# A change to a kernel

A Trainium2 kernel in raw Bass. Each change is traced through the code before it is run; then its result is given, and at the end why.

## The inputs

From the reference program:

~~~python
kernel_name = 'mk_macaron_d1_jaxref_r8_867f2d'
_drawn_inputs = setup_inputs
def setup_inputs(seed: int=0):
    np.random.seed(seed)
    _w = jnp.asarray
    def _L0_attn_setup():
        import jax, jax.numpy as jnp
        import numpy as np
        B, L, D = (2, 256, 128)
        H, HD = (16, 64)
        LD = 32
        key = jax.random.key(seed)
        ks = jax.random.split(key, 6)
        s = lambda fan_in: 1.0 / np.sqrt(fan_in)
        x_bld = jax.random.normal(ks[0], (B, L, D), dtype=jnp.float32)
        Wq = jax.random.normal(ks[1], (D, H, HD), dtype=jnp.float32) * s(D)
        Wkv_down = jax.random.normal(ks[2], (D, LD), dtype=jnp.float32) * s(D)
        Wk_up = jax.random.normal(ks[3], (LD, H, HD), dtype=jnp.float32) * s(LD)
        Wv_up = jax.random.normal(ks[4], (LD, H, HD), dtype=jnp.float32) * s(LD)
        Wout = jax.random.normal(ks[5], (H, HD, D), dtype=jnp.float32) * s(H * HD)
        return {'x_bld': x_bld, 'Wq': Wq, 'Wkv_down': Wkv_down, 'Wk_up': Wk_up, 'Wv_up': Wv_up, 'Wout': Wout}
    _L0_attn_in = _L0_attn_setup()
    def _L0_ffn_setup():
        import jax, jax.numpy as jnp
        import numpy as np
        INT4_QMAX = 7.0
        def simulate_quantize_int4(w):
            scale = jnp.max(jnp.abs(w)) / INT4_QMAX
            q = jnp.clip(jnp.round(w / scale), -8.0, 7.0)
            return q * scale
        key = jax.random.key(seed)
        k_x, k_w, k_bias, k_a, k_b = jax.random.split(key, 5)
        d_in, features, rank = (128, 128, 16)
        x = jax.random.normal(k_x, (4, 1024, d_in), dtype=jnp.float32)
        kernel = jax.random.normal(k_w, (d_in, features), dtype=jnp.float32)
        bias = jax.random.normal(k_bias, (features,), dtype=jnp.float32)
        a = jax.random.normal(k_a, (d_in, rank), dtype=jnp.float32) * (1.0 / np.sqrt(d_in))
        b = jax.random.normal(k_b, (rank, features), dtype=jnp.float32) * 0.01
        return {'x': x, 'kernel': kernel, 'bias': bias, 'a': a, 'b': b}
    _L0_ffn_in = _L0_ffn_setup()
    _d = {'L0_attn_x_bld': _L0_attn_in['x_bld'], 'L0_attn_Wq': _L0_attn_in['Wq'], 'L0_attn_Wkv_down': _L0_attn_in['Wkv_down'], 'L0_attn_Wk_up': _L0_attn_in['Wk_up'], 'L0_attn_Wv_up': _L0_attn_in['Wv_up'], 'L0_attn_Wout': _L0_attn_in['Wout'], 'L0_ffn_kernel': _L0_ffn_in['kernel'], 'L0_ffn_bias': _L0_ffn_in['bias'], 'L0_ffn_a': _L0_ffn_in['a'], 'L0_ffn_b': _L0_ffn_in['b']}
    _x0 = _d['L0_attn_x_bld']
    _d['L0_attn_x_bld'] = jax.random.normal(jax.random.fold_in(jax.random.key(seed), 1), (16, 512, 128), dtype=_x0.dtype)
    del _x0
    return _d
def setup_inputs(seed=0):
    import zlib
    import numpy as np
    out = dict(_drawn_inputs(seed))
    spreads = {}
    factors = {'L0_ffn_a': 8.0, 'L0_ffn_b': 8.0}
    for name, (base, spread) in spreads.items():
        noise = np.random.default_rng([zlib.crc32(name.encode()), seed]).standard_normal(out[name].shape)
        drawn = base * np.exp(spread * noise) if base else spread * noise
        out[name] = jnp.asarray(drawn.astype(out[name].dtype))
    for name, factor in factors.items():
        out[name] = (out[name] * factor).astype(out[name].dtype)
    return out
~~~

## The kernel

This version passes the check below. Parts that the changes do not touch are left out, as marked.

~~~python
from contextlib import ExitStack
import concourse.bass as bass
from concourse import mybir
F32 = mybir.dt.float32
F32R = mybir.dt.float32r
ALU = mybir.AluOpType
ACT = mybir.ActivationFunctionType
AX = mybir.AxisListType
P = 128
B, L, D = 16, 512, 128
H, HD, LD = 16, 64, 32
RANK = 16
TT = L // P
HG = P // LD
G = H // HG
# ... lines 16 to 18 left out
KS = 3 * LD
QUINT = 5
MASK_ROWS = -(-P // QUINT)
STEP_BITS = 26
# ... lines 23 to 28 stand in the diff
HALF = H // 2
RING = 3
# ... lines 31 to 34 left out
A_ORDER = ([(0, u) for u in HALF_UNITS] + [(1, u) for u in HALF_UNITS[:A_DELAY]] + [(0, None)]
           + [(1, u) for u in HALF_UNITS[A_DELAY:]] + [(1, None)])
A_UNITS = len(A_ORDER)
MAX_T = [A_ORDER.index((half, None)) for half in range(2)]
LAST_OF_HALF = [max(v for v, (of, u) in enumerate(A_ORDER) if of == half and u) for half in range(2)]
T_UNITS = 3
STEPS = G * TT
SHARED = [L // (L - P * j) for j in range(TT)]
SHARED = [n - n % 2 if n > 1 else 1 for n in SHARED]
GROUP_SCORES = sum(HG // n for n in SHARED)
SCORES = G * GROUP_SCORES
DMA = 16
Q_DMAS = 3 * HG
def wait_batch(eng, sem, t, off, per, k):
    if isinstance(t, int):
        if t * per + off * per + k > 0:
            eng.wait_ge(sem, t * per + off * per + k)
    else:
# ... lines 53 to 69 stand in the diff
    with ctx:
        def sb(name, shape, dt=F32):
            return ctx.enter_context(nc.sbuf_tensor(name, shape, dt))
        def sem(name):
            return ctx.enter_context(nc.semaphore(name))
        x_tiles = x.rearrange("b (i p) d -> b p i d", p=P)
        out_tiles = out.rearrange("b (i p) d -> b p i d", p=P)
        wq_in = sb("wq_in", [P, H * HD])
        wk_in = sb("wk_in", [LD, H * HD])
        wv_in = sb("wv_in", [LD, H * HD])
        wout_in = sb("wout_in", [P, H // 2, D])
        wkv3 = sb("wkv3", [P, 3, LD])
        ffn_in = sb("ffn_in", [P, D])
        a_in = sb("a_in", [P, RANK])
        b_in = sb("b_in", [RANK, D])
        half_bias = sb("half_bias", [P, D])
        identity = sb("identity", [P, P])
        ones = sb("ones", [P, P])
        neg_half = sb("neg_half", [P, TT])
        group_ones = sb("group_ones", [P, G, LD])
        wq_t = sb("wq_t", [P, H // 2, D])
        wk_t = sb("wk_t", [P, H // 2, LD])
        wv_t = sb("wv_t", [P, H // 2, LD])
        a_t = sb("a_t", [RANK, P])
        w_query = sb("w_query", [P, H // 2, 2, LD])
        w_out = sb("w_out", [P, G, D])
        w_ffn = sb("w_ffn", [P, D])
        absmax = sb("absmax", [P, 4])
        quant = sb("quant", [P, 2, D])
        x_in = sb("x_in", [P, 2, TT, D])
        xb = sb("xb", [P, TT, D])
        x1 = sb("x1", [P, 2, TT, D])
        x1_back = sb("x1_back", [P, TT, D])
        x2 = sb("x2", [P, TT, D])
        x2b = sb("x2b", [P, TT, D])
        x3 = sb("x3", [P, TT, D])
        f_stats = sb("f_stats", [P, 2, TT, 6])
        f_mv = sb("f_mv", [P, 2, TT, 2])
        f_var = sb("f_var", [P, 2, TT])
        f_rstd = sb("f_rstd", [P, 2, TT])
        f_shift = sb("f_shift", [P, 2, TT])
        t_stats = sb("t_stats", [P, TT, 6])
        t_mv = sb("t_mv", [P, TT, 2])
        t_var = sb("t_var", [P, TT])
        t_rstd = sb("t_rstd", [P, TT])
        t_shift = sb("t_shift", [P, 2, TT])
        xn = sb("xn", [P, TT, D])
        xn_t = sb("xn_t", [P, L])
        xn3 = sb("xn3", [P, TT, D])
        xn3_t = sb("xn3_t", [P, L])
        q_high = sb("q_high", [P, G, L], F32R)
        q_low = sb("q_low", [P, G, L], F32R)
        lat_staged = sb("lat_staged", [P, TT, LD])
        keys_staged = sb("keys_staged", [KS, L], F32R)
        q_stack = [sb(f"q_stack{i}", [KM, H, L], F32R) for i in range(2)]
        keys = [sb(f"keys{i}", [KM, KEY_BLOCKS, P], F32R) for i in range(2)]
# ... lines 126 to 129 left out
        probs = [sb(f"probs{i}", [P, HG, L]) for i in range(BUFS)]
        den = sb("den", [P, L])
        den_inv = sb("den_inv", [P, L])
# ... lines 133 to 140 stand in the diff
        w_loaded = sem("w_loaded")
        const_made = sem("const_made")
        w_pe = sem("w_pe")
        w_dve = sem("w_dve")
        w_chain = sem("w_chain")
        x_loaded = [sem("x_loaded0"), sem("x_loaded1")]
        xb_made = sem("xb_made")
        f_dve = sem("f_dve")
        f_moments = sem("f_moments")
        f_pool = sem("f_pool")
        f_rstd_made = sem("f_rstd_made")
        f_normed = sem("f_normed")
        f_full = sem("f_full")
        f_free = sem("f_free")
# ... lines 155 to 157 left out
        x1_loaded = sem("x1_loaded")
        q_stacked = [sem("q_stacked0"), sem("q_stacked1")]
        keys_landed = sem("keys_landed")
        lat_landed = sem("lat_landed")
        a_full = sem("a_full")
# ... lines 163 to 169 stand in the diff
        p_ready = sem("p_ready")
        pv_done = sem("pv_done")
        y_full = sem("y_full")
        y_free = sem("y_free")
        den_free = sem("den_free")
        den_made = sem("den_made")
        y_normed = sem("y_normed")
        t_dve = sem("t_dve")
        t_moments = sem("t_moments")
        t_pool = sem("t_pool")
        t_rstd_made = sem("t_rstd_made")
        x2b_made = sem("x2b_made")
        t_normed = sem("t_normed")
        t_full = sem("t_full")
        t_free = sem("t_free")
        out_stored = sem("out_stored")
        waits_passed = sem("waits_passed")
        def wait_batch_alone(eng, sem, t, off, per, k):
            wait_batch(eng, sem, t, off, per, k)
            eng.sem_inc(waits_passed, 1)
# ... lines 190 to 192 left out
        def is_first(t):
            return isinstance(t, int) and t == -2
        def front_bank(t, u):
            own = (score0, score1, y_bank, den_bank)
            return own[u - 3] if is_first(t) and 3 <= u < 3 + G else aux
# ... lines 198 to 203 stand in the diff
            sp.dma_start(x_in[:, 0], x_tiles[0]).then_inc(x_loaded[0], DMA)
            for dst, src in (
                (ffn_in[:], ffn_w), (a_in[:], ffn_a), (b_in[:], ffn_b),
# ... lines 207 to 225 stand in the diff
                    wait_batch_alone(sp, a_free, t, 1 - half, A_UNITS, MAX_T[half] + 1)
                    dst = q_stack[(1 + half + par) % 2][KC:KM, half * HALF:(half + 1) * HALF, :]
                    sp.dma_start(dst.rearrange("o h (i q) -> o (h i) q", q=P).bitcast(F32),
# ... lines 229 to 243 left out
                if prep:
                    wait_batch_alone(sp, f_free, t, 2, F_UNITS, 2)
                    sp.dma_start(out_tiles[t + 2], x1[:, par]).then_inc(x1_saved[par], DMA)
# ... lines 247 to 258 stand in the diff
                    place_max(0)
                if end:
# ... lines 261 to 271 stand in the diff
            for saved in x1_saved:
                sp.wait_ge(saved, DMA * B // 2)
        @block.gpsimd
        def _(pool):
# ... lines 276 to 280 left out
            nc.gpsimd.affine_select(out=identity[:], in_=identity[:], compare_op=ALU.not_equal, fill=1.0, base=0,
                                    pattern=[[-1, P]], channel_multiplier=1).then_inc(const_made, 1)
            for g in range(G):
                nc.gpsimd.memset(group_ones[:, g, g::G], 1.0).then_inc(const_made, 1)
# ... lines 285 to 311 stand in the diff
                    wait_batch_alone(pool, moments, t, off, per, per)
                    nc.gpsimd.tensor_scalar(var, mv[:, :, 1], EPS, None, ALU.add).then_inc(chain, 1)
                    nc.gpsimd.tensor_scalar(shift[:, 0], mv[:, :, 0], -1.0, None, ALU.mult).then_inc(chain, 1)
# ... lines 315 to 323 left out
                def scale_y(g):
                    wait_batch(pool, den_made, t, -1, TT + G, TT + 1 + g)
                    if g == 0:
                        wait_batch(pool, y_free, t, -1, G, G)
                    nc.gpsimd.tensor_tensor(y_norm[:, g, :], y_sb[:, g, :], y_norm[:, g, :], ALU.mult).then_inc(y_normed, 1)
# ... lines 329 to 335 stand in the diff
                        scale_and_bias(f_moments, 2, 2, f_mv[:, 1], f_var[:, 1], f_rstd[:, 1], f_shift,
                                       f_pool, 4, f_rstd_made)
# ... lines 338 to 346 left out
                    if attend:
                        n = min(P, L)
                        wait_batch_alone(pool, exp_done, t, 0, SCORES, score_unit(s, HG - 1) + 1)
# ... lines 350 to 359 stand in the diff
                                                ALU.add).then_inc(x2b_made, 1)
# ... lines 361 to 366 stand in the diff
                    n, heads = L - P * (s % TT), SHARED[s % TT]
                    if e % heads:
                        return
                    u = score_unit(s, e)
                    wait_batch(act, s_full, t, 0, SCORES, u + 1)
                    if e == 0:
                        wait_batch(act, pv_done, t, 0, STEPS, s - BUFS + 1)
                    nc.scalar.activation(probs[s % BUFS][:, e:e + heads, 0:n],
                                         scores[u % 2][:, 0:heads * n].rearrange("p (e q) -> p e q", e=heads),
                                         ACT.Exp).then_inc(exp_done, 1)
# ... lines 377 to 380 left out
                def normalise(dst, src, rstd, shift, tiles):
                    for i in tiles:
                        last = nc.scalar.activation(dst[:, i, :], src[:, i, :], ACT.Identity, bias=shift[:, 1, i:i + 1],
# ... lines 384 to 403 stand in the diff
                    if prep and s - 1 in FRONT_AT:
                        u = FRONT_AT.index(s - 1)
                        wait_batch(act, f_full, t, 2, F_UNITS, u + 1)
# ... lines 407 to 411 left out
                        elif u == 3 + G:
                            wait_batch(act, keys_landed, t, 2, DMA, 0)
                            nc.scalar.activation(keys_staged[:], front_bank(t, u)[0:KS, :], ACT.Copy).then_inc(kh_made, 1)
                        elif u == 4 + G:
# ... lines 416 to 421 stand in the diff
                        normalise(xn3, x2, t_rstd, t_shift, range(TT // 2, TT)).then_inc(t_normed, 1)
                    if attend:
# ... lines 424 to 426 left out
                    if s >= LAG and (s - LAG + 1) % TT == 0 and attend:
# ... lines 428 to 433 stand in the diff
            pe.wait_ge(ffn_loaded, 4 * DMA)
            pe.wait_ge(const_made, 5 + G)
# ... lines 436 to 461 stand in the diff
                    g, j = divmod(s, TT)
                    n, heads = L - P * j, SHARED[j]
# ... lines 464 to 469 stand in the diff
                    for i in range(heads):
                        last = nc.tensor.matmul(scores[u % 2][:, i * n:(i + 1) * n], keys[par][:, PLAIN_BLOCK[j], :],
# ... lines 472 to 493 left out
                def max_unit(v):
                    half, unit = A_ORDER[v]
                    off, bank = 1, ring[v % RING]
                    if v == MAX_T[1]:
                        off = 0
                    wait_batch(pe, a_free, t, off, A_UNITS, v - RING + 1)
                    if unit is None:
                        wait_batch(pe, max_made, t, off, 2, half + 1)
                        nc.tensor.transpose(bank[0:MAX_TILES, 0:P], maxima[:, half * MAX_TILES:(half + 1) * MAX_TILES],
                                            identity[:]).then_inc(a_full, 1)
                        return
                    if v in (0, MAX_T[0] - A_DELAY):
                        wait_batch(pe, q_stacked[half], t, 1, Q_DMAS * DMA, Q_DMAS * DMA)
# ... lines 507 to 513 stand in the diff
                            blocks = slice(DIAG_BLOCK[0], DIAG_BLOCK[0] + 1)
                        elif j == 1:
                            blocks = slice(PLAIN_BLOCK[0], DIAG_BLOCK[1] + 1, DIAG_BLOCK[1] - PLAIN_BLOCK[0])
                        elif j == 2:
                            blocks = slice(DIAG_BLOCK[2], PLAIN_BLOCK[1] + 1)
                        else:
                            blocks = slice(PLAIN_BLOCK[0], DIAG_BLOCK[3] + 1)
                        n = P * (j + 1)
                        last = nc.tensor.matmul(bank[:, col:col + n], q_stack[1 - par][0:KC, half * HALF + h, j * P:(j + 1) * P],
                                                keys[1 - par][0:KC, blocks, :], start=True, stop=True)
                        col += n
                    last.then_inc(a_full, 1)
# ... lines 526 to 570 left out
                def tail_unit(u):
                    tail_waits(u)
                    if u == 1:
                        wait_batch(pe, t_normed, t, -1, 1, 1)
                        for i in range(TT):
                            last = nc.tensor.transpose(aux[:, i * P:(i + 1) * P], xn3[:, i, :], identity[:])
                    else:
                        for i in range(TT):
                            last = nc.tensor.matmul(aux[:, i * D:(i + 1) * D], xn3_t[:, i * P:(i + 1) * P], w_ffn[:],
                                                    start=True, stop=True)
# ... lines 581 to 590 stand in the diff
                    if attend:
# ... lines 592 to 611 left out
                    if s == TAIL_AT[0]:
                        for i in range(TT):
                            if end:
                                project_out(i)
# ... lines 616 to 621 stand in the diff
            dve.wait_ge(ffn_loaded, 4 * DMA)
            nc.vector.tensor_scalar(half_bias[:], half_bias[:], 0.5, None, ALU.mult).then_inc(w_dve, 1)
# ... lines 624 to 637 left out
            dve.wait_ge(w_pe, 1)
            nc.vector.tensor_copy(a_t[:], score0[0:RANK, 0:P])
# ... lines 640 to 650 stand in the diff
            link(nc.vector.tensor_scalar(quant[:, 1], quant[:, 0], -ROUND, QMAX, ALU.add, ALU.min))
            link(nc.vector.tensor_scalar(quant[:, 0], quant[:, 1], -QMAX - 1.0, absmax[:, 3:4], ALU.max, ALU.mult))
            link(nc.vector.tensor_tensor(quant[:, 1], score0[:, 0:D], quant[:, 0], ALU.add))
            nc.vector.tensor_scalar(w_ffn[:], quant[:, 1], 0.5, None, ALU.mult).then_inc(w_dve, 1)
            dve.wait_ge(f_rstd_made, 1)
            for i in range(TT):
# ... lines 657 to 671 stand in the diff
                    for i in range(TT):
                        last = nc.vector.bn_stats(stats[:, i, :], src[:, i, :])
                    last.then_inc(chain, 1)
                def moments(stats, mv, chain, per, k, off, done):
                    wait_batch_alone(dve, chain, t, off, per, k)
                    for i in range(TT):
                        last = nc.vector.bn_aggr(mv[:, i, :], stats[:, i, :])
                    last.then_inc(done, 1)
                def max_unit(v):
                    half, unit = A_ORDER[v]
# ... lines 682 to 688 stand in the diff
                        return
                    h, j = half * HALF + unit[0][0], unit[0][1]
                    if j == 3:
                        out, seg = maxima[:, h * TT + j:h * TT + j + 1], bank[:]
                    elif j == 2:
                        out, seg = block_max[:, h, :], bank[:].rearrange("q (b k) -> q b k", k=P)
                    else:
                        out, seg = maxima[:, h * TT + j:(h + 2) * TT:TT], bank[:].rearrange("q (e k) -> q e k", e=2)
                    nc.vector.tensor_reduce(out, seg, AX.X, ALU.max).then_inc(a_free, 1)
                    if v == LAST_OF_HALF[half]:
                        heads = slice(half * HALF, (half + 1) * HALF)
                        rows = maxima[:].rearrange("q (h j) -> q h j", j=TT)
                        wait_batch(dve, a_free, t, 1, A_UNITS, v + 1)
                        nc.vector.tensor_reduce(rows[:, heads, 2], block_max[:, heads, 0:3], AX.X, ALU.max)
                        nc.vector.tensor_copy(rows[:, heads, 0], block_max[:, heads, 3]).then_inc(max_made, 1)
                def invert(k):
                    if k == 0:
                        wait_batch(dve, den_free, t, -1, 1, 1)
                    part = slice(k * P, (k + 1) * P)
                    nc.vector.reciprocal(den_inv[:, part], den[:, part]).then_inc(den_made, 1)
                def spread(g):
                    if g == 0:
                        wait_batch_alone(dve, den_made, t, -1, TT + G, TT)
# ... lines 712 to 756 stand in the diff
                        nc.vector.tensor_tensor(q_low[:, g, :], front_bank(t, 3 + g)[:], q_high[:, g, :].bitcast(F32),
                                                ALU.subtract).then_inc(f_free, 1)
                    if prep and s == FRONT_AT[3 + G] + 1:
                        wait_batch(dve, kh_made, t, 2, 1, 1)
# ... lines 761 to 791 stand in the diff
            rounds(dve, one_round)
# ... lines 793 to 813 left out
~~~

## The check

Each version is built for the chip and then run in the instruction-level simulator with its race detector on. The run must end, and the outputs must be finite and agree with the reference within bounds. A version can fail by a data race, a semaphore race, a deadlock, NaN or inf, wrong values, a read of memory that it has not written, or a refusal by the build. The simulator fills memory that was never written with NaN and refuses most reads of bytes that still belong to an earlier tile.

## Change 1, to the kernel above

~~~diff
--- before.py
+++ after.py
@@ -23,6 +23,7 @@
 KC = KS + MASK_ROWS
 KM = KC + 1
 KEY_BLOCKS = 8
+MASK_STEPS = 2 * QUINT + 8 + 2 * TT
 DIAG_BLOCK = [5, 6, 0, 4]
 PLAIN_BLOCK = [1, 2, 3, 7]
 F_UNITS = 9
@@ -53,17 +54,19 @@
         eng.wait_ge(sem, t * per + (off * per + k))
 def nth(par):
     return DMA // 2, DMA - DMA // 2 * par
-A_SHARE = [0, 2, 2, 2, 2, 2, 3, 4, 3, 3, 3, 4, 3, 3, 3, 2]
-assert sum(A_SHARE) == A_UNITS - 1 and len(A_SHARE) == STEPS
+A_AT = [[], [0, 1, 1], [0, 2, 3], [], [2, 3, 3, 5], [0, 5], [1, 4], [2, 2], [0, 3, 3, 5], [0, 1, 4], [0, 2], [0, 1, 1, 4, 5], [0, 1, 2, 3], [0, 0, 1, 3], [1, 2], [4]]
+assert sum(len(at) for at in A_AT) == A_UNITS - 1 and len(A_AT) == STEPS
 def units_of(s):
-    first = sum(A_SHARE[:s])
-    return list(range(first, first + A_SHARE[s]))
+    first = sum(len(at) for at in A_AT[:s])
+    return list(range(first, first + len(A_AT[s])))
 def score_unit(s, e):
     g, j = divmod(s, TT)
     return g * GROUP_SCORES + sum(HG // n for n in SHARED[:j]) + e // SHARED[j]
-FRONT_AT = [1, 2, 5, 6, 8, 9, 11, 13, 14]
+FRONT_AT = [0, 1, 4, 5, 8, 9, 11, 13, 14]
 TAIL_AT = [7, 10, 12]
 LAG = 2
+INVERT_AT = [2, 3]
+SPREAD_AT = [4, 5]
 BUFS = 4
 def macaron_block(nc, x, wq, wkv_down, wk_up, wv_up, wout, ffn_w, ffn_bias, ffn_a, ffn_b, out):
     ctx = ExitStack()
@@ -133,8 +136,8 @@
         y_sb = sb("y_sb", [P, G, L])
         y_norm = sb("y_norm", [P, G, L])
         banks = [ctx.enter_context(nc.psum_tensor(f"bank{i}", [P, L], F32)) for i in range(8)]
-        mask_q = probs[0][0:MASK_ROWS, 0, 0:P]
-        mask_keys = probs[1][:, 0:2, :].rearrange("r e (b k) -> r (e b) k", k=P)
+        mask_q = probs[0][KS:KC, 0, 0:P]
+        mask_k = probs[1][KS:KC, 0, 0:P]
         ring, (aux, score0, score1, y_bank, den_bank) = banks[:RING], banks[RING:]
         scores = [score0, score1]
         ffn_loaded = sem("ffn_loaded")
@@ -163,7 +166,7 @@
         a_free = sem("a_free")
         max_made = sem("max_made")
         mask_made = sem("mask_made")
-        mask_landed = sem("mask_landed")
+        mask_kept = sem("mask_kept")
         max_landed = [sem("max_landed0"), sem("max_landed1")]
         s_full = sem("s_full")
         exp_done = sem("exp_done")
@@ -198,6 +201,16 @@
         def rounds(eng, one_round):
             for t in range(-2, B + 1):
                 one_round(t, t % 2)
+        def stack_head(eng, par, half, e):
+            g0 = 2 * half
+            for part, src in enumerate((q_high, q_high, q_low)):
+                dst = q_stack[par][part * LD:(part + 1) * LD, g0 * HG:(g0 + 2) * HG, :]
+                dst = dst.rearrange("c (g e) l -> c g e l", e=HG)[:, :, e, :]
+                eng.dma_start(dst.bitcast(F32), src[e * LD:(e + 1) * LD, g0:g0 + 2, :].bitcast(F32)).then_inc(q_stacked[half], DMA)
+        def place_keys(eng, par):
+            staged = keys_staged[:].rearrange("c (b k) -> c b k", k=P).bitcast(F32)
+            for to, of in ((slice(1, 5), slice(0, 4)), (slice(5, 7), slice(0, 2)), (slice(0, 8, 7), slice(2, 4))):
+                eng.dma_start(keys[par][0:KS, to, :].bitcast(F32), staged[:, of, :]).then_inc(keys_landed, DMA)
         block = ctx.enter_context(nc.Block())
         @block.sync
         def _(sp):
@@ -207,19 +220,6 @@
                 (half_bias[:], ffn_bias.rearrange("(o f) -> o f", o=1).broadcast_to([P, D])),
             ):
                 sp.dma_start(dst, src).then_inc(ffn_loaded, DMA)
-            for dst, src in (
-                (wq_in[:], wq.rearrange("d h k -> d (h k)")),
-                (wk_in[:], wk_up.rearrange("c h k -> c (h k)")),
-                (wv_in[:], wv_up.rearrange("c h k -> c (h k)")),
-                (wout_in[:], wout.rearrange("(g e) k o -> (e k) g o", e=2)),
-                (wkv3[:, 0, :], wkv_down), (wkv3[:, 1, :], wkv_down), (wkv3[:, 2, :], wkv_down),
-            ):
-                sp.dma_start(dst, src).then_inc(w_loaded, DMA)
-            sp.wait_ge(mask_made, 2 * QUINT + 9)
-            for i in range(2):
-                sp.dma_start(keys[i][KS:KM].bitcast(F32), mask_keys[0:MASK_ROWS + 1]).then_inc(mask_landed, DMA)
-                sp.dma_start(q_stack[i][KS:KC].rearrange("r h (i q) -> r (h i) q", q=P).bitcast(F32),
-                             mask_q[:, None, :].broadcast_to([MASK_ROWS, H * TT, P])).then_inc(mask_landed, DMA)
             def one_round(t, par):
                 attend, top, prep, end = stages(t)
                 def place_max(half):
@@ -247,12 +247,8 @@
                 def stack_queries(half):
                     wait_batch_alone(sp, f_free, t, 2, F_UNITS, 3 + 2 * (half + 1))
                     wait_batch_alone(sp, s_full, t, 0, SCORES, SCORES // 2 * (half + 1))
-                    g0 = 2 * half
                     for e in range(HG):
-                        for part, src in enumerate((q_high, q_high, q_low)):
-                            dst = q_stack[par][part * LD:(part + 1) * LD, g0 * HG:(g0 + 2) * HG, :]
-                            dst = dst.rearrange("c (g e) l -> c g e l", e=HG)[:, :, e, :]
-                            sp.dma_start(dst.bitcast(F32), src[e * LD:(e + 1) * LD, g0:g0 + 2, :].bitcast(F32)).then_inc(q_stacked[half], DMA)
+                        stack_head(sp, par, half, e)
                 if prep:
                     stack_queries(0)
                 if top:
@@ -261,11 +257,10 @@
                     wait_batch_alone(sp, t_free, t, -1, T_UNITS, 3)
                     sp.dma_start(out_tiles[t - 1], x3[:]).then_inc(out_stored, DMA)
                 if prep:
-                    wait_batch_alone(sp, f_free, t, 2, F_UNITS, 8)
-                    wait_batch_alone(sp, s_full, t, 0, SCORES, SCORES)
-                    staged = keys_staged[:].rearrange("c (b k) -> c b k", k=P).bitcast(F32)
-                    for to, of in ((slice(1, 5), slice(0, 4)), (slice(5, 7), slice(0, 2)), (slice(0, 8, 7), slice(2, 4))):
-                        sp.dma_start(keys[par][0:KS, to, :].bitcast(F32), staged[:, of, :]).then_inc(keys_landed, DMA)
+                    if not is_first(t):
+                        wait_batch_alone(sp, f_free, t, 2, F_UNITS, 8)
+                        wait_batch_alone(sp, s_full, t, 0, SCORES, SCORES)
+                        place_keys(sp, par)
                     stack_queries(1)
             rounds(sp, one_round)
             sp.wait_ge(out_stored, DMA * B)
@@ -285,27 +280,34 @@
                 pool.wait_ge(const_made, 6 + g)
             for r in range(QUINT):
                 nc.gpsimd.memset(mask_q[:, r::QUINT], 2.0 ** (STEP_BITS * (2 - r))).then_inc(mask_made, 1)
-            nc.gpsimd.memset(mask_keys[:], 1.0).then_inc(mask_made, 1)
-            pool.wait_ge(mask_made, QUINT + 1)
+            pool.wait_ge(mask_made, QUINT)
             nc.gpsimd.affine_select(out=mask_q, in_=mask_q, compare_op=ALU.is_ge, fill=0.0, base=0,
                                     pattern=[[1, P]], channel_multiplier=-QUINT).then_inc(mask_made, 1)
-            nc.gpsimd.memset(mask_keys[0:MASK_ROWS], 0.0).then_inc(mask_made, 1)
-            pool.wait_ge(mask_made, QUINT + 3)
+            pool.wait_ge(mask_made, QUINT + 1)
             nc.gpsimd.affine_select(out=mask_q, in_=mask_q, compare_op=ALU.is_ge, fill=0.0, base=QUINT - 1,
                                     pattern=[[-1, P]], channel_multiplier=QUINT).then_inc(mask_made, 1)
-            first = mask_keys[0:MASK_ROWS, DIAG_BLOCK[0], :]
-            for r in range(QUINT):
-                nc.gpsimd.memset(first[:, r::QUINT], -2.0 ** (STEP_BITS * (r - 2) - 6)).then_inc(mask_made, 1)
-            pool.wait_ge(mask_made, 2 * QUINT + 4)
-            nc.gpsimd.affine_select(out=first, in_=first, compare_op=ALU.is_ge, fill=-2.0 ** 74, base=QUINT - 1,
-                                    pattern=[[-1, P]], channel_multiplier=QUINT).then_inc(mask_made, 1)
-            pool.wait_ge(mask_made, 2 * QUINT + 5)
-            nc.gpsimd.affine_select(out=first, in_=first, compare_op=ALU.is_ge, fill=0.0, base=0,
-                                    pattern=[[1, P]], channel_multiplier=-QUINT).then_inc(mask_made, 1)
-            pool.wait_ge(mask_made, 2 * QUINT + 6)
-            for j in range(1, TT):
-                nc.gpsimd.tensor_copy(mask_keys[0:MASK_ROWS, DIAG_BLOCK[j], :], first).then_inc(mask_made, 1)
+            pool.wait_ge(mask_made, QUINT + 2)
             pool.wait_ge(w_dve, 1)
+            def mask_keys():
+                base = QUINT + 2
+                pool.wait_ge(xb_made, 1)
+                for i in range(2):
+                    nc.gpsimd.memset(keys[i][KS:KM].bitcast(F32), 1.0).then_inc(mask_made, 1)
+                for r in range(QUINT):
+                    nc.gpsimd.memset(mask_k[:, r::QUINT], -2.0 ** (STEP_BITS * (r - 2) - 6)).then_inc(mask_made, 1)
+                pool.wait_ge(mask_made, base + 2 + QUINT)
+                nc.gpsimd.affine_select(out=mask_k, in_=mask_k, compare_op=ALU.is_ge, fill=-2.0 ** 74, base=QUINT - 1,
+                                        pattern=[[-1, P]], channel_multiplier=QUINT).then_inc(mask_made, 1)
+                for i in range(2):
+                    nc.gpsimd.memset(keys[i][KS:KC].bitcast(F32), 0.0).then_inc(mask_made, 1)
+                pool.wait_ge(mask_made, base + 5 + QUINT)
+                nc.gpsimd.affine_select(out=mask_k, in_=mask_k, compare_op=ALU.is_ge, fill=0.0, base=0,
+                                        pattern=[[1, P]], channel_multiplier=-QUINT).then_inc(mask_made, 1)
+                pool.wait_ge(mask_made, base + 6 + QUINT)
+                for i in range(2):
+                    for block in DIAG_BLOCK:
+                        nc.gpsimd.tensor_copy(keys[i][KS:KC, block, :], mask_k).then_inc(mask_made, 1)
+                pool.wait_ge(mask_made, MASK_STEPS)
             def one_round(t, par):
                 attend, top, prep, end = stages(t)
                 def scale_and_bias(moments, per, off, mv, var, rstd, shift, chain, links, done):
@@ -329,7 +331,7 @@
                 for s in range(STEPS):
                     if is_first(t) and s == 0:
                         first_rstd(2)
-                    if t + 3 < B and s == STEPS - 1:
+                    if t + 3 < B and s == STEPS - 2:
                         first_rstd(3)
                     if prep and s == FRONT_AT[1] + 2:
                         wait_batch(pool, f_normed, t, 1, 2, 2)
@@ -350,10 +352,12 @@
                         diag = probs[s % BUFS][:, :, 0:n]
                         nc.gpsimd.affine_select(out=diag, in_=diag, compare_op=ALU.is_ge, fill=0.0, base=0,
                                                 pattern=[[0, HG], [1, n]], channel_multiplier=-1).then_inc(p_ready, 1)
-                    if prep and s == FRONT_AT[0]:
+                    if prep and s == 0:
                         wait_batch(pool, f_free, t, 1, F_UNITS, 2)
                         nc.gpsimd.tensor_tensor(xb[:], x_in[:, par], half_bias[:, None, :].broadcast_to([P, TT, D]),
                                                 ALU.add).then_inc(xb_made, 1)
+                    if is_first(t) and s == 0:
+                        mask_keys()
                     if end and s == TAIL_AT[1]:
                         wait_batch(pool, t_free, t, -1, T_UNITS, 1)
                         nc.gpsimd.tensor_tensor(x2b[:], x2[:], half_bias[:, None, :].broadcast_to([P, TT, D]),
@@ -361,6 +365,21 @@
             rounds(pool, one_round)
         @block.scalar
         def _(act):
+            for dst, src in (
+                (wq_in[:], wq.rearrange("d h k -> d (h k)")),
+                (wk_in[:], wk_up.rearrange("c h k -> c (h k)")),
+                (wv_in[:], wv_up.rearrange("c h k -> c (h k)")),
+                (wout_in[:], wout.rearrange("(g e) k o -> (e k) g o", e=2)),
+                (wkv3[:, 0, :], wkv_down), (wkv3[:, 1, :], wkv_down), (wkv3[:, 2, :], wkv_down),
+            ):
+                act.dma_start(dst, src).then_inc(w_loaded, DMA)
+            def mask_queries(i):
+                for h in range(0, H, HG):
+                    last = nc.scalar.activation(q_stack[i][KS:KC, h:h + HG, :].rearrange("r h (i q) -> r (h i) q", q=P),
+                                                mask_q[:, None, :].broadcast_to([MASK_ROWS, HG * TT, P]), ACT.Copy)
+                last.then_inc(mask_kept, 1)
+            act.wait_ge(mask_made, QUINT + 2)
+            mask_queries(0)
             def one_round(t, par):
                 attend, top, prep, end = stages(t)
                 def exp(s, e):
@@ -384,20 +403,8 @@
                                                     scale=rstd[:, i:i + 1])
                     return last
                 for s in range(STEPS):
-                    if attend:
-                        exp(s, 0)
-                    if prep and s == FRONT_AT[2]:
-                        wait_batch(act, f_full, t, 2, F_UNITS, 1)
-                        wait_batch(act, f_rstd_made, t, 2, 2, 2)
-                        normalise(xn, x1[:, par], f_rstd[:, 1], f_shift, range(TT // 2))
-                    if end and s == TAIL_AT[1]:
-                        wait_batch(act, t_rstd_made, t, -1, 1, 1)
-                        normalise(xn3, x2, t_rstd, t_shift, range(TT // 2))
-                    if s == LAG and end:
-                        wait_batch(act, pv_done, t, -1, STEPS, STEPS)
-                        nc.scalar.activation(den[:], den_bank[:], ACT.Copy).then_inc(den_free, 1)
-                    if attend:
-                        exp(s, 1)
+                    if t == -1 and s == STEPS // 2:
+                        mask_queries(1)
                     if end and s - 1 == TAIL_AT[1]:
                         wait_batch(act, t_full, t, -1, T_UNITS, 2)
                         nc.scalar.activation(xn3_t[:], aux[:], ACT.Copy).then_inc(t_free, 1)
@@ -416,6 +423,20 @@
                             wait_batch(act, lat_landed, t, 2, DMA, 0)
                             nc.scalar.activation(lat_staged[:].rearrange("p i c -> p (i c)"), front_bank(t, u)[:, 0:TT * LD],
                                                  ACT.Copy).then_inc(f_free, 1)
+                    if attend:
+                        exp(s, 0)
+                    if prep and s == FRONT_AT[2]:
+                        wait_batch(act, f_full, t, 2, F_UNITS, 1)
+                        wait_batch(act, f_rstd_made, t, 2, 2, 2)
+                        normalise(xn, x1[:, par], f_rstd[:, 1], f_shift, range(TT // 2))
+                    if end and s == TAIL_AT[1]:
+                        wait_batch(act, t_rstd_made, t, -1, 1, 1)
+                        normalise(xn3, x2, t_rstd, t_shift, range(TT // 2))
+                    if s == LAG and end:
+                        wait_batch(act, pv_done, t, -1, STEPS, STEPS)
+                        nc.scalar.activation(den[:], den_bank[:], ACT.Copy).then_inc(den_free, 1)
+                    if attend:
+                        exp(s, 1)
                     if prep and s == FRONT_AT[2]:
                         normalise(xn, x1[:, par], f_rstd[:, 1], f_shift, range(TT // 2, TT)).then_inc(f_normed, 1)
                     if end and s == TAIL_AT[1]:
@@ -428,6 +449,9 @@
                         read_y(0, (s - LAG) // TT)
                     if attend:
                         exp(s, 3)
+                if is_first(t):
+                    act.wait_ge(f_free, 8)
+                    place_keys(act, par)
             rounds(act, one_round)
         @block.tensor
         def _(pe):
@@ -436,26 +460,29 @@
             nc.tensor.transpose(score0[0:RANK, 0:P], a_in[:], identity[:])
             pe.wait_ge(w_dve, 2)
             nc.tensor.transpose(score1[0:1, 0:P], absmax[:, 0:1], identity[:]).then_inc(w_pe, 1)
+            pe.wait_ge(w_dve, 3)
+            nc.tensor.matmul(score0[:, 0:D], a_t[:], b_in[:], start=True, stop=True)
+            nc.tensor.matmul(score1[:, 0:1], ones[0:1, :], absmax[0:1, 2:3], start=True, stop=True).then_inc(w_pe, 1)
             pe.wait_ge(w_loaded, 7 * DMA)
             for j in range(H // 2):
                 nc.tensor.transpose(ring[j // 4][:, (j % 4) * P:(j % 4 + 1) * P], wq_in[:, j * P:(j + 1) * P], identity[:])
                 nc.tensor.transpose(ring[2][:, j * LD:(j + 1) * LD], wk_in[:, j * P:(j + 1) * P], identity[0:LD, 0:LD])
                 last = nc.tensor.transpose(aux[:, j * LD:(j + 1) * LD], wv_in[:, j * P:(j + 1) * P], identity[0:LD, 0:LD])
             last.then_inc(w_pe, 1)
-            pe.wait_ge(w_dve, 3)
-            nc.tensor.matmul(score0[:, 0:D], a_t[:], b_in[:], start=True, stop=True)
-            nc.tensor.matmul(score1[:, 0:1], ones[0:1, :], absmax[0:1, 2:3], start=True, stop=True).then_inc(w_pe, 1)
-            pe.wait_ge(w_dve, 4)
-            for odd, (q_bank, o_bank) in enumerate(((ring[0], y_bank), (ring[1], den_bank))):
-                rows = slice(odd * HD, (odd + 1) * HD)
+            pe.wait_ge(w_dve, 5)
+            def weight_products():
                 for j in range(H // 2):
-                    e, g = (2 * j + odd) % HG, (2 * j + odd) // HG
-                    nc.tensor.matmul(q_bank[:, j * LD:(j + 1) * LD], wq_t[rows, j, :], wk_t[rows, j, :],
-                                     start=True, stop=True)
-                    last = nc.tensor.matmul(o_bank[e * LD:(e + 1) * LD, g * D:(g + 1) * D], wv_t[rows, j, :],
-                                            wout_in[rows, j, :], start=True, stop=True)
-            last.then_inc(w_pe, 1)
-            pe.wait_ge(w_dve, 5)
+                    for odd, (q_bank, o_bank) in enumerate(((ring[0], y_bank), (ring[1], den_bank))):
+                        rows = slice(odd * HD, (odd + 1) * HD)
+                        nc.tensor.matmul(q_bank[:, j * LD:(j + 1) * LD], wq_t[rows, j, :], wk_t[rows, j, :],
+                                         start=True, stop=True)
+                for j in range(H // 2):
+                    for odd, (q_bank, o_bank) in enumerate(((ring[0], y_bank), (ring[1], den_bank))):
+                        rows = slice(odd * HD, (odd + 1) * HD)
+                        e, g = (2 * j + odd) % HG, (2 * j + odd) // HG
+                        last = nc.tensor.matmul(o_bank[e * LD:(e + 1) * LD, g * D:(g + 1) * D], wv_t[rows, j, :],
+                                                wout_in[rows, j, :], start=True, stop=True)
+                last.then_inc(w_pe, 1)
             def one_round(t, par):
                 attend, top, prep, end = stages(t)
                 def score(s, e):
@@ -464,6 +491,8 @@
                     if e % heads:
                         return
                     u = score_unit(s, e)
+                    if t == 0 and u == 0:
+                        pe.wait_ge(mask_kept, 2)
                     if e == 0 and j == 0 and g % 2 == 0:
                         wait_batch(pe, max_landed[g // 2], t, 0, DMA, DMA)
                     wait_batch(pe, exp_done, t, 0, SCORES, u - 1)
@@ -507,7 +536,8 @@
                     if v == 0:
                         wait_batch(pe, keys_landed, t, 1, 3 * DMA, 3 * DMA)
                         if isinstance(t, int) and t == -1:
-                            pe.wait_ge(mask_landed, 4 * DMA)
+                            pe.wait_ge(mask_kept, 1)
+                            pe.wait_ge(mask_made, 2 * QUINT + 8 + TT - 1)
                     col = 0
                     for h, j in unit:
                         if j == 0:
@@ -581,10 +611,9 @@
                     last.then_inc(t_full, 1)
                 for s in range(STEPS):
                     tiles = units_of(s) if top else []
-                    slots = 6 + (TT if s == TAIL_AT[0] else 0)
                     def max_units(slot):
-                        for n, v in enumerate(tiles):
-                            if n * slots // len(tiles) == slot:
+                        for v, at in zip(tiles, A_AT[s]):
+                            if at == slot:
                                 max_unit(v)
                     off, back = (0, s - LAG) if s >= LAG else (-1, s - LAG + STEPS)
                     weigh = attend if s >= LAG else end
@@ -616,6 +645,8 @@
                             max_units(6 + i)
                     if prep and s in FRONT_AT:
                         front_unit(FRONT_AT.index(s))
+                    if is_first(t) and s == FRONT_AT[1]:
+                        weight_products()
             rounds(pe, one_round)
         @block.vector
         def _(dve):
@@ -640,11 +671,6 @@
             link(nc.vector.tensor_reduce(absmax[0:1, 1:2], score1[0:1, 0:P], AX.X, ALU.max))
             nc.vector.tensor_scalar(absmax[0:1, 2:3], absmax[0:1, 1:2], 1.0 / QMAX, None, ALU.mult).then_inc(w_dve, 1)
             dve.wait_ge(w_pe, 2)
-            for i in range(2):
-                nc.vector.tensor_copy(wq_t[:, i * 4:(i + 1) * 4, :].rearrange("p j d -> p (j d)"), ring[i][:])
-            nc.vector.tensor_copy(wk_t[:].rearrange("p j c -> p (j c)"), ring[2][:, 0:H // 2 * LD])
-            nc.vector.tensor_copy(wv_t[:].rearrange("p j c -> p (j c)"), aux[:, 0:H // 2 * LD]).then_inc(w_dve, 1)
-            dve.wait_ge(w_pe, 3)
             link(nc.vector.tensor_copy(absmax[:, 3:4], score1[:, 0:1]))
             link(nc.vector.reciprocal(absmax[:, 1:2], absmax[:, 3:4]))
             link(nc.vector.tensor_scalar(quant[:, 0], ffn_in[:], absmax[:, 1:2], ROUND, ALU.mult, ALU.add))
@@ -657,15 +683,21 @@
                 last = nc.vector.tensor_scalar(xn[:, i, :], x_in[:, 0, i, :], f_mv[:, 0, i, 0:1], f_rstd[:, 0, i:i + 1],
                                                ALU.subtract, ALU.mult)
             last.then_inc(f_normed, 1)
-            dve.wait_ge(w_pe, 4)
-            for odd, (q_bank, o_bank) in enumerate(((ring[0], y_bank), (ring[1], den_bank))):
-                last = nc.vector.tensor_scalar(w_query[:, :, odd, :],
-                                               q_bank[:, 0:H // 2 * LD].rearrange("p (j c) -> p j c", c=LD),
-                                               HD ** -0.5, None, ALU.mult)
-                for e in (odd, odd + 2):
-                    rows = slice(e * LD, (e + 1) * LD)
-                    last = nc.vector.tensor_copy(w_out[rows].rearrange("p g o -> p (g o)"), o_bank[rows, :])
-            last.then_inc(w_dve, 1)
+            dve.wait_ge(w_pe, 3)
+            for i in range(2):
+                nc.vector.tensor_copy(wq_t[:, i * 4:(i + 1) * 4, :].rearrange("p j d -> p (j d)"), ring[i][:])
+            nc.vector.tensor_copy(wk_t[:].rearrange("p j c -> p (j c)"), ring[2][:, 0:H // 2 * LD])
+            nc.vector.tensor_copy(wv_t[:].rearrange("p j c -> p (j c)"), aux[:, 0:H // 2 * LD]).then_inc(w_dve, 1)
+            def keep_products():
+                dve.wait_ge(w_pe, 4)
+                for odd, (q_bank, o_bank) in enumerate(((ring[0], y_bank), (ring[1], den_bank))):
+                    nc.vector.tensor_scalar(w_query[:, :, odd, :],
+                                            q_bank[:, 0:H // 2 * LD].rearrange("p (j c) -> p j c", c=LD),
+                                            HD ** -0.5, None, ALU.mult)
+                    for e in (odd, odd + 2):
+                        rows = slice(e * LD, (e + 1) * LD)
+                        last = nc.vector.tensor_copy(w_out[rows].rearrange("p g o -> p (g o)"), o_bank[rows, :])
+                last.then_inc(w_dve, 1)
             def one_round(t, par):
                 attend, top, prep, end = stages(t)
                 def statistics(src, stats, chain):
@@ -682,7 +714,7 @@
                     off, bank = 1, ring[v % RING]
                     if v == MAX_T[1]:
                         off = 0
-                    wait_batch_alone(dve, a_full, t, off, A_UNITS, v + 1)
+                    wait_batch(dve, a_full, t, off, A_UNITS, v + 1)
                     if unit is None:
                         wait_batch(dve, max_landed[half], t, 1 - half, DMA, 0)
                         nc.vector.tensor_scalar(max_t[half][:], bank[0:MAX_TILES, 0:P], -1.0, None, ALU.mult).then_inc(a_free, 1)
@@ -712,45 +744,46 @@
                     nc.vector.stream_shuffle(y_norm[:, g, :], den_inv[:], [g] * LD).then_inc(den_made, 1)
                 for s in range(STEPS):
                     tiles = units_of(s) if top else []
-                    for v in tiles[:1]:
-                        max_unit(v)
-                    if t + 3 < B and s == STEPS - 2:
-                        wait_batch(dve, x_loaded[1 - par], t, 3, *nth(1 - par))
-                        statistics(x_in[:, 1 - par], f_stats[:, 0], f_dve)
-                        moments(f_stats[:, 0], f_mv[:, 0], f_dve, 2, 1, 3, f_moments)
-                    if prep and s == 0 and not is_first(t):
-                        wait_batch(dve, f_rstd_made, t, 2, 2, 1)
-                        wait_batch(dve, f_full, t, 1, F_UNITS, 3)
-                        for i in range(TT):
-                            last = nc.vector.tensor_scalar(xn[:, i, :], x_in[:, par, i, :], f_mv[:, 0, i, 0:1],
-                                                           f_rstd[:, 0, i:i + 1], ALU.subtract, ALU.mult)
-                        last.then_inc(f_normed, 1)
                     if prep and s == FRONT_AT[1] + 1:
                         wait_batch(dve, f_full, t, 2, F_UNITS, 2)
                         wait_batch(dve, xb_made, t, 2, 1, 1)
                         wait_batch(dve, x1_saved[par], t, 0, *nth(par))
                         nc.vector.tensor_tensor(x1[:, par].rearrange("p i d -> p (i d)"), aux[:],
                                                 xb[:].rearrange("p i d -> p (i d)"), ALU.add).then_inc(f_free, 1)
-                    if end:
-                        if s == LAG:
-                            invert(0)
-                        elif s == LAG + 2:
-                            invert(3)
-                        elif s == LAG + 3:
-                            spread(2)
-                        elif s == TAIL_AT[0] + 1:
-                            wait_batch(dve, t_full, t, -1, T_UNITS, 1)
-                            wait_batch(dve, x1_loaded, t, -1, DMA, DMA)
-                            nc.vector.tensor_tensor(x2[:].rearrange("p i d -> p (i d)"), aux[:],
-                                                    x1_back[:].rearrange("p i d -> p (i d)"), ALU.add).then_inc(t_free, 1)
-                        elif s == TAIL_AT[2] + 1:
-                            wait_batch(dve, t_full, t, -1, T_UNITS, 3)
-                            wait_batch(dve, x2b_made, t, -1, 1, 1)
-                            wait_batch(dve, out_stored, t, -1, DMA, 0)
-                            nc.vector.tensor_tensor(x3[:].rearrange("p i d -> p (i d)"), aux[:],
-                                                    x2b[:].rearrange("p i d -> p (i d)"), ALU.add).then_inc(t_free, 1)
-                    for v in tiles[1:2]:
+                    if end and s == TAIL_AT[0] + 1:
+                        wait_batch(dve, t_full, t, -1, T_UNITS, 1)
+                        wait_batch(dve, x1_loaded, t, -1, DMA, DMA)
+                        nc.vector.tensor_tensor(x2[:].rearrange("p i d -> p (i d)"), aux[:],
+                                                x1_back[:].rearrange("p i d -> p (i d)"), ALU.add).then_inc(t_free, 1)
+                    if end and s == TAIL_AT[2] + 1:
+                        wait_batch(dve, t_full, t, -1, T_UNITS, 3)
+                        wait_batch(dve, x2b_made, t, -1, 1, 1)
+                        wait_batch(dve, out_stored, t, -1, DMA, 0)
+                        nc.vector.tensor_tensor(x3[:].rearrange("p i d -> p (i d)"), aux[:],
+                                                x2b[:].rearrange("p i d -> p (i d)"), ALU.add).then_inc(t_free, 1)
+                    for v in tiles[:1]:
                         max_unit(v)
+                    if t + 3 < B and s == STEPS - 3:
+                        wait_batch(dve, x_loaded[1 - par], t, 3, *nth(1 - par))
+                        statistics(x_in[:, 1 - par], f_stats[:, 0], f_dve)
+                        moments(f_stats[:, 0], f_mv[:, 0], f_dve, 2, 1, 3, f_moments)
+                    if t + 3 < B and s == STEPS - 1:
+                        wait_batch(dve, f_rstd_made, t, 3, 2, 1)
+                        wait_batch(dve, f_full, t, 2, F_UNITS, 3)
+                        for i in range(TT):
+                            last = nc.vector.tensor_scalar(xn[:, i, :], x_in[:, 1 - par, i, :], f_mv[:, 0, i, 0:1],
+                                                           f_rstd[:, 0, i:i + 1], ALU.subtract, ALU.mult)
+                        last.then_inc(f_normed, 1)
+                    if prep and s == FRONT_AT[1] + 1:
+                        wait_batch(dve, f_free, t, 2, F_UNITS, 2)
+                        statistics(x1[:, par], f_stats[:, 1], f_dve)
+                        moments(f_stats[:, 1], f_mv[:, 1], f_dve, 2, 2, 2, f_moments)
+                    if is_first(t) and s == FRONT_AT[1] + 1:
+                        keep_products()
+                    if end and s == TAIL_AT[0] + 1:
+                        wait_batch(dve, t_free, t, -1, T_UNITS, 1)
+                        statistics(x2, t_stats, t_dve)
+                        moments(t_stats, t_mv, t_dve, 1, 1, -1, t_moments)
                     if prep and s - 1 in FRONT_AT[3:3 + G]:
                         g = FRONT_AT.index(s - 1) - 3
                         wait_batch(dve, qh_made, t, 2, G, g + 1)
@@ -761,31 +794,19 @@
                         low = keys_staged[LD:2 * LD, :]
                         nc.vector.tensor_tensor(low, front_bank(t, 3 + G)[LD:2 * LD, :], low.bitcast(F32),
                                                 ALU.subtract).then_inc(f_free, 1)
-                    if prep and s == FRONT_AT[1] + 1:
-                        wait_batch(dve, f_free, t, 2, F_UNITS, 2)
-                        statistics(x1[:, par], f_stats[:, 1], f_dve)
-                    if end and s == TAIL_AT[0] + 1:
-                        wait_batch(dve, t_free, t, -1, T_UNITS, 1)
-                        statistics(x2, t_stats, t_dve)
-                    if end and s == LAG + 2:
-                        spread(0)
-                    if end and s == LAG + 3:
-                        spread(3)
+                    for v in tiles[1:2]:
+                        max_unit(v)
+                    if end and s in INVERT_AT:
+                        invert(2 * INVERT_AT.index(s))
+                    if end and s in SPREAD_AT:
+                        spread(2 * SPREAD_AT.index(s))
                     for v in tiles[2:3]:
                         max_unit(v)
-                    if prep and s == FRONT_AT[1] + 1:
-                        moments(f_stats[:, 1], f_mv[:, 1], f_dve, 2, 2, 2, f_moments)
-                    if end and s == TAIL_AT[0] + 1:
-                        moments(t_stats, t_mv, t_dve, 1, 1, -1, t_moments)
-                    if end and s == LAG:
-                        invert(1)
-                    if end and s == LAG + 2:
-                        spread(1)
-                    for v in tiles[3:4]:
-                        max_unit(v)
-                    if end and s == LAG + 1:
-                        invert(2)
-                    for v in tiles[4:]:
+                    if end and s in INVERT_AT:
+                        invert(2 * INVERT_AT.index(s) + 1)
+                    if end and s in SPREAD_AT:
+                        spread(2 * SPREAD_AT.index(s) + 1)
+                    for v in tiles[3:]:
                         max_unit(v)
                     if attend and s == 0:
                         max_unit(MAX_T[1])
~~~

### Trace

1. Diff inventory, in order.
 - `MASK_STEPS` = 10+8+8 = 26.
 - `A_AT` replaces `A_SHARE`; `FRONT_AT` starts 0,1,4,5; `INVERT_AT` and `SPREAD_AT` are added.
 - `mask_q` and `mask_k` move to partitions 96..121 of probs[0] and probs[1]; `mask_landed` becomes `mask_kept`.
 - `stack_head` and `place_keys` become helpers; SP loses the weight loads, the mask DMAs and, in round -2, the keys placement.
 - Pool builds the key mask directly in `keys[i]` in round -2; `first_rstd(3)` moves to s=14 and xb to s=0.
 - ACT issues the weight loads, writes `q_stack` mask rows, runs front/tail evacuations before exp(s,0), and places keys once.
 - PE reorders its prologue; `weight_products` runs after front unit 1.
 - DVE reorders its prologue, adds `keep_products` at s=2, moves stats to s=13 and first xn to s=15, and regroups invert/spread.

2. Schedule counts. The `A_AT` lengths 0,3,3,0,4,2,2,2,4,3,2,5,4,4,2,1 sum to 41. The old shares sum to 10+3+4+9+4+9+2 = 41, so the assertion holds. Slots are ascending and at most 5. The old code set `slots` to 6, plus `TT` at `TAIL_AT[0]`. The calls for slots 0..5 are left out, so slot 5 in every step cannot be checked directly.

3. Mask counts. The prologue makes 5 memsets and two selects: 7. `mask_keys` adds 2 memsets (9), 5 memsets (14), one select (15), 2 zero memsets (17), one select (18) and 8 copies (26). Its waits are 14, 17, 18 and 26. Each in-place select follows its writer, and the zero memset of rows 96..121 follows the ones memset. Row 122 stays 1.0. Plain blocks hold 0.

4. Does PE start too early? At t=-1, v=0 it waits `2 * QUINT + 8 + TT - 1` = 21, yet the copies into keys[0] end at 22, and the fourth is block 4. A j=3 unit reads `slice(PLAIN_BLOCK[0], DIAG_BLOCK[3] + 1)`, blocks 1..4. Taken alone this is a race on block 4. Another path exists: PE also waits `keys_landed` 48. Those DMAs need `f_free` 8, hence the second xn, hence ACT's `f_rstd_made` 2. Pool makes that increment at s=3 of round -2, after `mask_keys` ended with `pool.wait_ge(mask_made, MASK_STEPS)` at s=0. Only the `first_rstd(2)` increment precedes it. All 26 are therefore complete; the short wait is redundant.

5. `q_stack` mask rows. Round -1 has par 1 and reads q_stack[0], with `mask_kept` 1 waited. q_stack[1] is first read by round 0's max units, at s=1 since `A_AT[0]` is empty; score u=0 at t=0 has waited `mask_kept` 2. The source probs[0] is read by ACT at t=-1, s=8 and first overwritten by exp at t=0 on the same strict-FIFO engine. probs[1] is overwritten by exp only behind the chain of step 4. Shapes: output is 26×16×128, and the input is broadcast to the same. Start partition 96 with 26 or 27 rows stays in one quadrant. Powers of two survive F32R. Whether `affine_select` counts channels from the operand's first row is not stated by the Trainium skill; nothing printed shows otherwise.

6. Prologue handshake. DVE gives w_dve 3, PE gives w_pe 2 and DVE gives w_dve 4 (w_ffn). PE's transposes give w_pe 3, the DVE copies give w_dve 5, and PE waits 5. There is no cycle. score0 is overwritten after w_dve 3, issued after the `a_t` copy and the score1 reduce. aux is free for front unit 0 because w_dve 5 covers the `wv_t` read.

7. Weight products. They write ring[0], ring[1], y_bank and den_bank after front unit 1, from tensors covered by w_dve 5. Rows 0:64 and 64:128 go to different banks. The Trainium skill's PSUM page warns that different row tiles writing one bank collide; here each bank has one row tile. DVE at s=2 does x1, statistics, then `dve.wait_ge(w_pe, 4)`; PE reaches that in its s=1. The result is w_dve 6, the same final count as before. The PE wait protecting `w_query` is in left-out lines. Its first user is unit 3, at s=5, after the products; the count still means w_query is ready.

8. First keys placement. ACT ends round -2 with `act.wait_ge(f_free, 8)`. Could the latent copy's increment supply the eighth? ACT issues that copy only after f_full 9. Units 7 and 8 share aux, so unit 8 has to follow the subtraction that frees it; that wait line is omitted. SP's round -1 placement needs f_free 17, produced after PE has passed its v=0 wait for 48, so increments do not mix. SP's queries half 1 waits f_free 7, which is enough for q_high/q_low.

9. xn moved to s=15. DVE waits `f_rstd_made` (t+3)*2+1 and `f_full` (t+2)*9+3. At t=-2 these are 3 and 3; at t=12 they are 31 and 129. f_full 3 means PE's second transpose has read xn, and that second f_normed precedes this increment. Pool's s=14 rstd needs DVE's s=13 moments (`f_dve` value (t+3)*2+1, after the second statistics at s=2). x_in for batch t+3 is loaded in left-out SP lines standing before the x1 save, so the load is not behind s=14 work. The xb read at s=0 follows Pool's own earlier wait on those moments.

10. Slots and deadlock. Unit v waits on a_free v-2. PE s=1 does 0,1,2 freely; s=2 needs 1,2,3, all freed by DVE in s=1. At s=11 PE does 25..29, the last needing a_free 27 and so unit 26, the second DVE handles in s=11. DVE's step 11 has no front/tail wait before it: s-1 = 10 is not a front step. At s=12 its `qh_made` wait sits between positions, after v=30. PE s=11 needed only units up to 26, so front unit 6 gets issued. At s=15 DVE handles v=40 before waiting for Pool's s=14. No cycle appears.

11. ACT evacuations before exp(s,0). They wait for PE's step s-1. A one- or two-unit score lookahead needs exps already issued in step s-1, since score waits exp_done u-1. Front units before tail steps 7, 10, 12 number 4, 6, 7 both before and after, so aux turn order is preserved.

12. Invert and spread. Inverts 0,1 run at s=2 and 2,3 at s=3, then spreads 0..3 at s=4,5: `den_made` gets 4 then 4. spread(0) waits for 4. `invert(0)` waits on ACT's den copy at s=2, which needs only PE's back steps. Pool's thresholds TT+1+g match the order.

13. Forecast. No printed line yields a fault. The riskiest new access is PE's read of keys[0] block 4 behind a wait of 21, closed by `pool.wait_ge(mask_made, MASK_STEPS)` ahead of the rstd that feeds `keys_landed`. Remaining doubt lies in the left-out w_dve 6 wait, the slot calls and the select's channel origin. The version is expected to pass.

Verdict before the run: it passes the check (chance of passing: 77 in 100).

### Result

The version passed the check. It also gave the right result on a Trainium2 chip.

## Why change 1 passed

A near version failed with a data race:

~~~text
RaceCondition: Single-core race (core 0)
WRITE(probs0) without proper synchronization with prior op READ(probs0) which is Activation instruction #42, but this WRITE is only synchronized with Activation instructions through #37.
Prior Instruction I-1363 : ACT Activation out=[dt.float32r@q_stack1_set+792576:[[8192, 26], [1, 2048]]] in=[dt.float32@probs0_set+196608:[[2048, 26], [0, 16], [1, 128]], 0, 1, 0] func=ActivationFunctionType.Copy  update:S[mask_kept]++1
Current Instruction I-1365 : ACT Activation wait:S[s_full]>=1 out=[dt.float32@probs0_set:[[2048, 128], [1, 512]]] in=[dt.float32@bank4_set:[[512, 128], [1, 512]], 0, 1, 0] func=ActivationFunctionType.Exp  update:S[exp_done]++1
~~~

From that version to this one (the hunks that bear on the fault; 3 others are left out):

~~~diff
--- before.py
+++ after.py
@@ -405,4 +404,6 @@
                     return last
                 for s in range(STEPS):
+                    if t == -1 and s == STEPS // 2:
+                        mask_queries(1)
                     if end and s - 1 == TAIL_AT[1]:
                         wait_batch(act, t_full, t, -1, T_UNITS, 2)
@@ -452,6 +453,4 @@
                     act.wait_ge(f_free, 8)
                     place_keys(act, par)
-                if t == -1:
-                    mask_queries(1)
             rounds(act, one_round)
         @block.tensor
@@ -493,4 +492,6 @@
                         return
                     u = score_unit(s, e)
+                    if t == 0 and u == 0:
+                        pe.wait_ge(mask_kept, 2)
                     if e == 0 and j == 0 and g % 2 == 0:
                         wait_batch(pe, max_landed[g // 2], t, 0, DMA, DMA)
@@ -538,6 +539,4 @@
                             pe.wait_ge(mask_kept, 1)
                             pe.wait_ge(mask_made, 2 * QUINT + 8 + TT - 1)
-                        if isinstance(t, int) and t == 0:
-                            pe.wait_ge(mask_kept, 2)
                     col = 0
                     for h, j in unit:
~~~

The weak place is ACT's own reuse of probs[0]. `mask_queries(1)` reads `mask_q`, rows 96 to 121 of `probs[0]`, and the first exp of round 0 overwrites that buffer. At t=0, s=0 the `pv_done` threshold is negative, so that exp waits only for `s_full` 1.

The semaphore path that can be followed in the printed lines is on PE: `if t == 0 and u == 0:` with `pe.wait_ge(mask_kept, 2)` precedes the score matmul that raises `s_full` to 1. The chain is read, `mask_kept` 2, score, `s_full` 1, exp.

The near version waited for `mask_kept` 2 only inside `max_unit` at v == 0. `A_AT[0]` is empty, so that came after the first score. Its message names exactly this pair: I-1363, the Copy out of probs0 updating `mask_kept`, and I-1365, the Exp writing probs0 with `S[s_full]>=1`, synchronized only through Activation #37, not #42.

The deciding rule comes from the message: the checker wants a semaphore path or an explicit drain even between two instructions of one engine when, as here on ScalarE, the later one overwrites what the earlier one reads. The Trainium skill calls ScalarE's queue strict FIFO. The repair also moved the read to `s == STEPS // 2`, ahead of later ACT work of round -1. The message counts ACT instructions in order, so that move may order the two as well. Neither half of the repair was run alone.

The trace in hindsight. The forecast was right. Step 5 came nearest: it cited "score u=0 at t=0 has waited `mask_kept` 2", but used it for q_stack[1]. For probs[0] it relied on "on the same strict-FIFO engine". That phrase is true of the queue but did not satisfy the checker in the near version; the PE wait, carried on by `s_full`, gives the semaphore path that step 5 did not apply to probs[0]. Step 13 therefore named another access as riskiest.

Steps 2 and 13 (slot calls), 7 and 13 (`w_dve` 6 wait), 8 (the aux wait) and 9 (the x_in load) touched left-out lines. Step 5's channel origin for `affine_select` was left open. The pass and the correct chip result settle these for this version.

To carry over. When an engine reads a buffer as a one-time source and later overwrites it itself, follow the overwriting instruction's own semaphore wait back to that read. A wait for the read that another engine makes after it has signalled the overwrite does not order the two.
